# Transformer layer with attention and ternary squared-ReLU feed-forward by seven-product matrix multiplication

A Trainium2 kernel in raw Bass for eight cores, and a series of changes to it. Each change is traced through the code, then its result is given.

In the main loop the kernel forms each block matrix product from seven smaller products taken in `ORDER`, accumulated on TensorE into PSUM banks that `BANK` assigns, and combined by vector and scalar ops in per-step `run` callbacks. `pieces` turns each result into the seven operand combinations, stored as a high part and a low part through a ring of staging buffers to HBM. `Prog` keeps one instruction queue per engine; `op` gives every marked op a count on its engine's semaphore and, outside TensorE, a wait that leaves at most the directly preceding op unfinished. The main loop runs over units (step, product): `load_chunks` and `load_b` fetch operands on the sync queue, `product` issues the matmuls, and side work such as the `y1t` transposes and the ternary weights is pumped in between. Buffers are handed over through token lists such as `srce_free`, `misc_free`, `yin_free` and `cell_free`.

## The inputs

The reference program's inputs, by name, type and shape, before any split over the cores:

~~~text
L0_attn_hidden_states: float32 [8, 2048, 2048]
L0_attn_w_qkv: float32 [6144, 2048]
L0_attn_b_qkv: float32 [6144]
L0_attn_w_out: float32 [2048, 2048]
L0_attn_b_out: float32 [2048]
L0_ffn_w_fc: float32 [5120, 2048]
L0_ffn_w_proj: float32 [2048, 5120]
~~~

## The kernel

This version passes the check below. Parts that the changes do not touch are left out, as marked.

~~~python
import contextlib
import numpy as np
import concourse.bass as bass
import concourse.mybir as mybir
from concourse.bass_utils import run_bass_kernel_spmd
F32 = mybir.dt.float32
BF16 = mybir.dt.bfloat16
FP16 = mybir.dt.float16
FP8 = mybir.dt.float8e4
AL = mybir.AluOpType
AF = mybir.ActivationFunctionType
AX = mybir.AxisListType
KB = 1024
ENGINES = ("sync", "gpsimd", "scalar", "vector", "tensor")
ENGSEM = {"vector": "sV", "scalar": "sA", "gpsimd": "sG", "tensor": "sP"}
ORDER = (1, 6, 7, 5, 2, 3, 4)
BANK = {1: 0, 2: 0, 6: 1, 5: 1, 3: 1, 7: 2, 4: 2}
OPENS = (1, 6, 7)
SLICED = (1, 2, 4, 5, 7, 6, 3)
TERN_A = {1: 0, 2: 1, 4: 3, 5: 4, 6: 5, 7: 6, 3: 7}
TERN_B = {1: 0, 2: 2, 3: 3, 5: 4, 6: 5, 7: 6, 4: 7}
EPS = 1e-5
INV_SQRT_H = float(1.0 / np.sqrt(np.float32(2048.0)))
INV_N = 1.0 / 10485760.0
class Prog:
# ... lines 26 to 29 left out
    def op(self, eng, fn, waits=(), mark=True):
        tok = None
        waits = list(waits)
        if mark:
            sem = ENGSEM[eng]
            n = self.total.get(sem, 0)
            if eng != "tensor" and n > 1:
                waits.append((sem, n - 1))
            self.total[sem] = n + 1
            tok = (sem, n + 1)
        self.queue[eng].append((fn, [t for t in waits if t is not None],
                                (tok[0], 1) if mark else None))
        return tok
# ... lines 43 to 47 left out
    def finalize(self):
        nc = self.nc
        handles = {}
        with contextlib.ExitStack() as stack:
            for name in self.total:
                handles[name] = stack.enter_context(nc.semaphore(name))
# ... lines 54 to 71 left out
def build_core():
    nc = bass.Bass("TRN2", target_bir_lowering=False)
    def ext(name, shape):
        return nc.dram_tensor(name, shape, F32, kind="ExternalInput").ap()
# ... lines 76 to 83 left out
    out_hbm = nc.dram_tensor("out", [2048, 2048], F32, kind="ExternalOutput").ap()
    def scratch(name, shape, dt=BF16):
        return nc.dram_tensor(name, shape, dt).ap()
# ... lines 87 to 99 left out
    AREA = 204 * KB
    base = (nc.sbuf_top - AREA) & ~31
    regions = []
    def region(name, off, size):
        assert off + size <= AREA, (name, off)
        ap = nc.alloc_sbuf_tensor_at(name, [128, size // 2], BF16, offset=base + off).ap()
        regions.append((off, size, ap))
    def at(off, n, dt, of=None):
        size = 4 if dt == F32 else 1 if dt == FP8 else 2
        for r_off, r_size, ap in regions:
            if of is not None and of != r_off:
                continue
            if r_off <= off and off + n * size <= r_off + r_size:
                part = ap[:, (off - r_off) // 2:(off - r_off + n * size) // 2]
                return part if dt == BF16 else part.bitcast(dt)
        raise AssertionError((off, n))
    idn = nc.alloc_sbuf_tensor("idn", [128, 128], F32).ap()
    ones = nc.alloc_sbuf_tensor("ones", [128, 128], F32).ap()
    bqkv = nc.alloc_sbuf_tensor("bqkv_sb", [128, 48], F32).ap()
    absacc = nc.alloc_sbuf_tensor("absacc", [128, 80], F32).ap()
    st = nc.alloc_sbuf_tensor("st", [128, 128], F32).ap()
    bn = nc.alloc_sbuf_tensor("bn", [128, 384], F32).ap()
    assert nc.sbuf_base <= base, (nc.sbuf_base, base)
    RINV, RS1, NMR1, RS2, NMR2, MV = 0, 16, 32, 48, 64, 80
    CEPS, CABS, CMEAN, CTHR, CNTHR, CS, MCOL = 82, 83, 85, 87, 89, 91, 92
    def col(c, n=1):
        return st[:, c:c + n]
# ... lines 127 to 143 left out
    pb = [nc.alloc_psum_tensor("pb%d" % i, [128, 512], F32).ap() for i in range(8)]
    P = Prog(nc)
    P.op("gpsimd", lambda e: e.memset(idn, 0.0))
    t_idn = P.op("gpsimd", lambda e: e.affine_select(
        out=idn, in_=idn, compare_op=AL.not_equal, fill=1.0, base=0,
        pattern=[[-1, 128]], channel_multiplier=1), waits=[("sG", P.total["sG"])])
    P.op("gpsimd", lambda e: e.memset(ones, 1.0))
    t_const = P.op("gpsimd", lambda e: e.memset(col(CEPS), EPS))
# ... lines 152 to 161 left out
    def stage_store(i, n, outs_ins, waits, held=()):
        toks = None
        for out, in_ in outs_ins:
            toks = P.dma("gpsimd", out, in_, "dG%d" % i, waits=waits)
        for k in range(i, i + n):
            stage_free[k] = [toks] + list(held)
        return toks
    def all_stages():
        return [t for free in stage_free for t in free]
    def engines_now():
        return [(x, P.total[x]) for x in ("sV", "sA", "sG")]
# ... lines 173 to 181 left out
    sum_half = [at(SUM0 + KB * i, 256, F32) for i in range(4)]
    def stage_place(kind, width, hi_dt, key, store_aps, parts=2):
        def place(p):
            i, free = stage_take()
            raw = STG0 + 2 * KB * i
            if kind == "A":
                vh = at(raw, 1024, hi_dt).rearrange("p (a h c) -> p a h c", a=parts, h=2)[:, :, 0, :]
                vl = at(raw, 1024, BF16).rearrange("p (a h c) -> p a h c", a=parts, h=2)[:, :, 1, :]
            else:
                vh = at(raw, 2 * width, hi_dt)[:, 0:width]
                vl = at(raw, 2 * width, BF16)[:, width:2 * width]
            def commit(t):
                stored(key, stage_store(i, 1, store_aps(p, at(raw, 2 * width, BF16)), [t]))
            return vh, vl, free, commit
        return place
    def pieces(src, toks, kind, place, buf, split=False):
        (s11, s12, s21, s22), (t11, t12, t21, t22) = src, toks
        us = 0.69 if buf[0].shape[1] == 512 else 0.43
        def arith(out, a, b, op, waits):
            return P.op("vector", lambda e: e.tensor_tensor(out, a, b, op=op), waits=waits)
        def high(p, ap, waits):
            vh, vl, free, commit = place(p)
            if kind == "A" and len(vh.shape) == 3:
                ap = ap.rearrange("p (a c) -> p a c", a=vh.shape[1])
            t = P.op("scalar", lambda e: e.activation(vh, ap, AF.Copy), waits=waits + free)
            return ap, vh, vl, t, commit
        def low(h):
            ap, vh, vl, t, commit = h
            t = P.op("vector", lambda e: e.tensor_tensor(vl, ap, vh, op=AL.subtract), waits=[t])
            commit(t)
            return t
        b1, b3, b2, b4 = buf
        if kind == "A":
            first = (s21, s22, AL.add, [t21, t22])
            third = (s11, s21, AL.subtract, [t11, t21])
            plain = ((1, s11, t11), (2, s12, t12), (4, s22, t22))
            names = (5, 7, 6, 3)
        else:
            first = (s12, s11, AL.subtract, [t12, t11])
            third = (s22, s12, AL.subtract, [t22, t12])
            plain = ((1, s11, t11), (2, s21, t21), (3, s22, t22))
            names = (5, 7, 6, 4)
        m1 = arith(b1, *first)
        h0 = high(*plain[0][:2], [plain[0][2]])
        h1 = high(*plain[1][:2], [plain[1][2]])
        low(h0)
        m3 = arith(b3, *third)
        h2 = high(*plain[2][:2], [plain[2][2]])
        low(h1)
        if kind == "A":
            m2 = arith(b2, b1, s11, AL.subtract, [m1])
        else:
            m2 = arith(b2, s22, b1, AL.subtract, [m1, t22])
        yield 5 * us
        h3 = high(names[0], b1, [m1])
        low(h2)
        m4 = arith(b4, plain[1][1], b2, AL.subtract, [m2])
        h4 = high(names[1], b3, [m3])
        low(h3)
        h5 = high(names[2], b2, [m2])
        low(h4)
        yield 4 * us
        h6 = high(names[3], b4, [m4])
        low(h5)
        if split:
            yield "split"
        t = low(h6)
        yield 2 * us
        return t
    def run_all(gen):
        try:
            while True:
                next(gen)
        except StopIteration as e:
            return e.value
    def to_b(dst, kt):
        def aps(p, sl):
            return [(dst[p - 1, :, kt * 1024:(kt + 1) * 1024], sl)]
        return aps
    def to_a_tokens(dst, kt):
        def aps(p, sl):
            return [(dst[:, p - 1, :, kt * 512:(kt + 1) * 512].rearrange("q p c -> p q c"),
                     sl.rearrange("p (q c) -> p q c", q=2))]
        return aps
    def to_a_rows(dst, kt):
        def aps(p, sl):
            return [(dst[:, p - 1, :, kt * 256:(kt + 1) * 256].rearrange("j p c -> p j c"),
                     sl.rearrange("p (j c) -> p j c", j=4))]
# ... lines 270 to 273 left out
    class Task:
        def __init__(self, keys, src, body, src_wait=None, load_eng="gpsimd"):
# ... lines 276 to 278 left out
            self.loaded = None
        def load(self):
            if self.loaded is None:
                i = srcp_pos[0]
# ... lines 283 to 294 left out
    def blocks_of(i):
        return [srcp[i][:, 512 * k:512 * (k + 1)] for k in range(4)]
    def task_step():
        t = tasks[0]
        if t.gen is None:
            t.start()
            if len(tasks) > 1 and tasks[1].loaded is None and (
                    tasks[1].src_wait is None or tasks[1].src_wait in done):
                if srcp_free[srcp_pos[0]] is not None:
                    tasks[1].load()
# ... lines 305 to 315 left out
    def pump(us):
        credit[0] = min(credit[0] + us, 3 * us)
        while tasks and credit[0] > 0:
            credit[0] -= task_step()
# ... lines 320 to 324 left out
        def body(i, tok):
            t = yield from pieces(blocks_of(i), [tok] * 4, kind,
                                  stage_place(kind, 512, BF16, key, store_aps), sums)
            return [t, (ENGSEM["scalar"], P.total["sA"])]
        return body
    def prep_task(kind, src, key, store_aps, last, eng="gpsimd"):
        return Task([key] if last else [], src, prep_body(kind, key, store_aps), load_eng=eng)
    def x_tasks():
        return [prep_task("B", xt_in[1, kt], ("x", 1), to_b(xs, kt), kt == 7) for kt in range(8)]
# ... lines 334 to 337 left out
        def body(i, tok):
            t = P.op("scalar", lambda e: e.activation(
                srcp[i], srcp[i], AF.Abs, accum_out=absacc[:, c:c + 1]), waits=[tok])
            abs_tok[0] = t
            yield 2.2
            return [t]
# ... lines 344 to 347 left out
    def tern_stats(w):
# ... lines 349 to 351 left out
        def part2():
            t1 = P.op("tensor", lambda e: e.matmul(
                pb[7][:, 0:1], ones, col(CABS + w), start=True, stop=True),
                waits=[t, t_const] + misc_free[1])
            t2 = P.op("vector", lambda e: e.tensor_scalar(
                col(CMEAN + w), pb[7][:, 0:1], INV_N, EPS, op0=AL.mult, op1=AL.max), waits=[t1])
            misc_free[1] = [t2]
            P.op("vector", lambda e: e.tensor_single_scalar(
                col(CTHR + w), col(CMEAN + w), 0.7, op=AL.mult), waits=[t2])
            t3 = P.op("vector", lambda e: e.tensor_single_scalar(
                col(CNTHR + w), col(CMEAN + w), -0.7, op=AL.mult), waits=[t2])
            thr_tok[w] = t3
            if w == 1:
                t4 = P.op("vector", lambda e: e.tensor_tensor(
                    col(CS), col(CMEAN), col(CMEAN), op=AL.mult), waits=[t2])
                t5 = P.op("vector", lambda e: e.tensor_tensor(
                    col(CS), col(CS), col(CMEAN + 1), op=AL.mult), waits=[t4])
                thr_tok[1] = t5
        later(2, part2)
    def tern_task(w, src, key, kind, dst_q, last):
        def body(i, tok):
            a, fa = stage_take()
            q = at(STG0 + 2 * KB * a, 2048, FP8)
            t1 = P.op("vector", lambda e: e.tensor_scalar(
                q, srcp[i], col(CNTHR + w), None, op0=AL.is_lt, saturate=False), waits=[tok, thr_tok[w]] + fa)
            t2 = P.op("vector", lambda e: e.scalar_tensor_tensor(
                q, srcp[i], col(CTHR + w), q, op0=AL.is_gt, op1=AL.subtract, saturate=False), waits=[t1])
            b, fb = stage_take()
            s = at(STG0 + 2 * KB * b, 2048, FP8)
            q11, q12, q21, q22 = [q[:, 512 * k:512 * (k + 1)] for k in range(4)]
            s1, s2, s3, s4 = [s[:, 512 * k:512 * (k + 1)] for k in range(4)]
            def arith(out, x, y, op, waits):
                return P.op("vector", lambda e: e.tensor_tensor(out, x, y, op=op, saturate=False), waits=waits)
            if kind == "A":
                t3 = arith(s1, q21, q22, AL.add, [t2] + fb)
                arith(s3, q11, q21, AL.subtract, [])
                t4 = arith(s2, s1, q11, AL.subtract, [t3])
                t5 = arith(s4, q12, s2, AL.subtract, [t4])
            else:
                t3 = arith(s1, q12, q11, AL.subtract, [t2] + fb)
                arith(s3, q22, q12, AL.subtract, [])
                t4 = arith(s2, q22, s1, AL.subtract, [t3])
                t5 = arith(s4, q21, s2, AL.subtract, [t4])
            stored(key, stage_store(a, 1, [(dst_q[0], q.rearrange("p (r c) -> p r c", r=4))], [t2], [t5]))
            stored(key, stage_store(b, 1, [(dst_q[1], s.rearrange("p (r c) -> p r c", r=4))], [t5]))
            yield 6.0
            return [t2]
        return Task([key] if last else [], src, body)
    def tern_fc(quad, kg):
        d = fcs[quad][:, :, kg * 512:(kg + 1) * 512]
        return tern_task(0, wfc_in[quad, kg], ("fc", quad), "A",
# ... lines 403 to 411 left out
    def later(n, fn):
        deferred.append((unit_no[0] + n, fn))
# ... lines 414 to 426 left out
    def softmax_task(qb, kt):
        def body(i, tok):
            e0 = srcp[i]
            t = None
            for r in range(2):
                t = P.op("vector", lambda e, r=r: e.tensor_tensor(
                    e0[:, 1024 * r:1024 * (r + 1)], e0[:, 1024 * r:1024 * (r + 1)], rm[qb],
                    op=AL.subtract), waits=[tok] + mb_tok[qb])
            t = P.op("scalar", lambda e: e.activation(e0, e0, AF.Exp, scale=INV_SQRT_H), waits=[t])
            if kt == 0:
                g = P.op("gpsimd", lambda e: e.tensor_tensor(
                    racc, e0[:, 0:1024], e0[:, 1024:2048], op=AL.add), waits=[t] + racc_free[0])
            else:
                g = P.op("gpsimd", lambda e: e.tensor_tensor(
                    racc, racc, e0[:, 0:1024], op=AL.add), waits=[t, ("sG", P.total["sG"])])
                g = P.op("gpsimd", lambda e: e.tensor_tensor(
                    racc, racc, e0[:, 1024:2048], op=AL.add), waits=[g])
            yield 2.4
            c = blocks_of(i)
            t2 = yield from pieces((c[0], c[2], c[1], c[3]), [t] * 4, "A", stage_place(
                "A", 512, FP16, ("e", qb), to_a_tokens(es[qb], kt)), sums)
            if kt == 7:
                later(3, lambda: row_sums(qb, g))
            return [t2, g, (ENGSEM["scalar"], P.total["sA"])]
        return Task([("e", qb)] if kt == 7 else [], ss[qb, kt], body, src_wait=("s", qb))
    def row_sums(qb, g):
        t = None
        for c in range(8):
            t = P.op("tensor", lambda e, c=c: e.matmul(
                pb[6][:, c:c + 1], racc[:, 128 * c:128 * (c + 1)], ones[:, 0:1],
                start=True, stop=True), waits=([g] + misc_free[0]) if c == 0 else (),
                mark=(c == 7))
        racc_free[0] = [t]
        t2 = P.op("vector", lambda e: e.reciprocal(col(RINV + 8 * qb, 8), pb[6][:, 0:8]), waits=[t])
        misc_free[0] = [t2]
        rinv_tok[qb] = t2
        done.add(("rinv", qb))
    def max_part1(qb):
        t = None
        for c in range(8):
            b = 6 + c // 4
            t = P.op("tensor", lambda e, c=c, b=b: e.transpose(
                pb[b][:, 128 * (c % 4):128 * (c % 4 + 1)], rm[qb][:, 128 * c:128 * (c + 1)], idn),
                waits=[rm_tok[qb], t_idn] + misc_free[b - 6], mark=(c % 4 == 3))
            if c % 4 == 3:
                m = P.op("vector", lambda e, b=b, c=c: e.tensor_reduce(
                    col(MCOL + 4 * (b - 6), 4), pb[b].rearrange("p (c k) -> p c k", c=4),
                    axis=AX.X, op=AL.max), waits=[t])
                misc_free[b - 6] = [m]
        for c in range(8):
# ... lines 477 to 480 left out
    def max_part2(qb, m, tp):
        toks = []
        for b in (6, 7):
            t = P.op("tensor", lambda e, b=b: e.matmul(
                pb[b], ones, racc[:, 512 * (b - 6):512 * (b - 5)], start=True, stop=True),
                waits=[m, t_const] + misc_free[b - 6])
            t2 = P.op("scalar", lambda e, b=b: e.copy(
                rm[qb][:, 512 * (b - 6):512 * (b - 5)], pb[b]), waits=[t, tp])
            misc_free[b - 6] = [t2]
            toks.append(t2)
# ... lines 491 to 500 left out
    def cadd(p, g, tok, c, bias):
        s = state[g]
        x, y, w = pb[3 * g], pb[3 * g + 1], pb[3 * g + 2]
        b0, b1 = bias if bias else (None, None)
        def add3(out, bank, b, sb_ap, waits):
            if b is None:
                return P.op("vector", lambda e: e.tensor_tensor(out, bank, sb_ap, op=AL.add),
                            waits=waits)
            return P.op("vector", lambda e: e.scalar_tensor_tensor(
                out, bank, b, sb_ap, op0=AL.add, op1=AL.add), waits=waits + [t_bqkv])
        if p == 1:
            s["t1"] = P.op("scalar", lambda e: e.copy(c[1], x), waits=[tok] + srce_free[g])
            bank_ok[(g, 0)] = [s["t1"]]
        elif p == 6:
            s["u2"] = add3(c[2], y, b1, c[1], [tok, s["t1"]] + srce_free[g])
            bank_ok[(g, 1)] = [s["u2"]]
        elif p == 7:
            s["p7"] = tok
        elif p == 5:
            t = add3(c[3], y, b1, c[1], [tok])
            bank_ok[(g, 1)] = [t]
            s["c22"] = P.op("vector", lambda e: e.tensor_tensor(c[3], w, c[3], op=AL.add),
                            waits=[t, s["p7"]])
            bank_ok[(g, 2)] = [s["c22"]]
        elif p == 3:
            s["c12"] = add3(c[1], y, b0, c[1], [tok])
            bank_ok[(g, 1)] = [s["c12"]]
        elif p == 4:
            s["c21"] = P.op("vector", lambda e: e.tensor_tensor(c[2], w, c[2], op=AL.add),
                            waits=[tok])
            bank_ok[(g, 2)] = [s["c21"]]
    def c11_copy(g, tok, c, bias):
        s = state[g]
        if bias:
            s["c11"] = P.op("scalar", lambda e: e.activation(
                c[0], pb[3 * g], AF.Identity, bias=bias[0]), waits=[tok, t_bqkv])
        else:
            s["c11"] = P.op("scalar", lambda e: e.copy(c[0], pb[3 * g]), waits=[tok])
        bank_ok[(g, 0)] = [s["c11"]]
    def to_operand(kind, key, place, bias_of=None):
# ... lines 541 to 554 left out
    def to_scores(qb, kt_of, first):
        def run(p, g, tok):
# ... lines 557 to 560 left out
            if p == 4:
                s = state[g]
                a = srce_all[g]
                toks = [s["c11"], s["c12"], s["c21"], s["c22"]]
                t = P.dma("gpsimd", ss[qb, kt_of(g)], a, "dS%d" % g, waits=toks)
                stored(("s", qb), t)
                if first and g == 0:
                    m = P.op("vector", lambda e: e.tensor_tensor(
                        rm[qb], a[:, 0:1024], a[:, 1024:2048], op=AL.max), waits=toks + rm_guard)
                else:
                    m = P.op("vector", lambda e: e.tensor_tensor(
                        rm[qb], rm[qb], a[:, 0:1024], op=AL.max), waits=toks + [rm_tok[qb]])
                    m = P.op("vector", lambda e: e.tensor_tensor(
                        rm[qb], rm[qb], a[:, 1024:2048], op=AL.max), waits=[m])
                rm_tok[qb] = m
                srce_free[g] = [t, m]
# ... lines 577 to 585 left out
    def row_scale(rt, rs, nmr):
# ... lines 587 to 591 left out
        t = P.op("vector", lambda e: e.scalar_tensor_tensor(
            col(nmr + rt), col(MV), -1.0, col(rs + rt), op0=AL.mult, op1=AL.mult), waits=[t])
        mv_free[0] = t
        return t
# ... lines 596 to 599 left out
    def to_rows(tile_of, scale_of, c_waits, finish):
        def run(p, g, tok):
# ... lines 602 to 604 left out
            def fold(i, j, ap, t):
                y = tile_of(g, i, j)
                return P.op("vector", lambda e: e.scalar_tensor_tensor(
                    y, ap, scale_of(g, i), y, op0=AL.mult, op1=AL.add), waits=[t] + c_waits(g, i))
            if p == 2:
                t = fold(0, 0, pb[3 * g], tok)
# ... lines 611 to 620 left out
        return run
    def out_step(qb, qh, ob):
        loaded = {}
        got = {}
# ... lines 625 to 641 left out
        def finish(g, i, j, t):
            jt = 2 * qh + g
            rt = qb * 8 + i * 4 + jt
            stats(rt, 2 * ob + j, yt[g][i][:, 512 * j:512 * (j + 1)], t)
            got[(g, i)] = got.get((g, i), 0) + 1
            if got[(g, i)] == 2:
                r0 = rows_of(qb, i, jt)
                t = P.dma("gpsimd", yraw[r0:r0 + 128, ob * 1024:(ob + 1) * 1024], yt[g][i],
                          "dW%d%d" % (g, i), waits=[t])
                yt_free[g][i] = [t, bn_tok[rt]]
                stored(("y", qb, qh), t)
                if ob == 1:
                    ln1_tok[rt] = row_scale(rt, RS1, NMR1)
                    if (g, i) == (1, 1):
                        done.add(("y", qb, qh))
                        later(2, lambda: add_y1t(qb, qh))
        run = to_rows(lambda g, i, j: yt[g][i][:, 512 * j:512 * (j + 1)], lambda g, i: col(RINV + qb * 8 + i * 4 + 2 * qh + g),
                      lambda g, i: [loaded[(g, i)], rinv_tok[qb]], finish)
        return begin, begin2, run
    bout_free = [[]]
    yin = [at(RM0 + 4 * KB * i, 1024, F32) for i in range(2)]
    ycp = [at(RM0 + 8 * KB + 2 * KB * i, 512, F32) for i in range(2)]
    yin_free = [[], []]
    ycp_free = [[]]
    y1t_queue = []
    y1t_no = [0]
    y1t_at = {"load": None, "norm": None}
    def add_y1t(sb, qh):
        for kt in range(8):
            y1t_queue.append(dict(sb=sb, qh=qh, kt=kt, slot=y1t_no[0] % 2))
            y1t_no[0] += 1
    def y1t_load(y):
        sb, qh, kt, i = y["sb"], y["qh"], y["kt"], y["slot"]
        v = yin[i].rearrange("p (r i c) -> p r i c", r=4, i=2)
        for r in range(4):
            r0 = rows_of(sb, r // 2, 2 * qh + r % 2)
            src = yraw[r0:r0 + 128, :].rearrange("p (i c) -> p i c", i=2)[
                :, :, 128 * kt:128 * kt + 128]
            y["tok"] = P.dma("sync", v[:, r], src, "dI%d" % i,
                             waits=(yin_free[i] + when(("y", sb, qh))) if r == 0 else ())
    def y1t_norm(y):
        t = yin[y["slot"]]
        for r in range(4):
            rt = y["sb"] * 8 + (r // 2) * 4 + 2 * y["qh"] + r % 2
            y["ok"] = P.op("scalar", lambda e, r=r, rt=rt: e.activation(
                t[:, 256 * r:256 * (r + 1)], t[:, 256 * r:256 * (r + 1)], AF.Identity,
                bias=col(NMR1 + rt), scale=col(RS1 + rt)), waits=[y["tok"], ln1_tok[rt]])
    def y1t_turn(y):
        sb, qh, kt = y["sb"], y["qh"], y["kt"]
        key = ("y1", sb)
        v = yin[y["slot"]].rearrange("p (r i c) -> p r i c", r=4, i=2)
        pt = None
        for i in range(2):
            for r in range(4):
                pt = P.op("tensor", lambda e, i=i, r=r: e.transpose(
                    pb[6 + i][:, 128 * r:128 * (r + 1)], v[:, r, i, :], idn),
                    waits=([y["ok"], t_idn] + misc_free[i]) if r == 0 else (), mark=(r == 3))
            cp = P.op("scalar", lambda e, i=i: e.copy(ycp[i], pb[6 + i]),
                      waits=[pt] + ycp_free[0])
            misc_free[i] = [cp]
        yin_free[y["slot"]] = [pt]
        c = [ycp[0][:, 0:256], ycp[0][:, 256:512], ycp[1][:, 0:256], ycp[1][:, 256:512]]
        def aps(p, sl):
            d = y1s[sb, p - 1, :, kt * 1024:(kt + 1) * 1024].rearrange("p (h c) -> p h c", h=2)
            return [(d[:, :, 256 * qh:256 * qh + 256], sl.rearrange("p (h c) -> p h c", h=2))]
        x = run_all(pieces(c, [cp] * 4, "B", stage_place("B", 256, FP16, key, aps), sum_half))
        ycp_free[0] = [x, (ENGSEM["scalar"], P.total["sA"])]
        if qh == 1 and kt == 7:
            done.add(key)
    def pump_y1t(n):
        for _ in range(n):
            if y1t_at["norm"]:
                y1t_turn(y1t_at["norm"])
            y1t_at["norm"] = None
            nxt = y1t_queue.pop(0) if y1t_queue else None
            if nxt:
                y1t_load(nxt)
            if y1t_at["load"]:
                y1t_norm(y1t_at["load"])
            y1t_at["norm"], y1t_at["load"] = y1t_at["load"], nxt
    def ensure_any(key):
        while key not in done:
            if y1t_queue or y1t_at["load"] or y1t_at["norm"]:
                pump_y1t(1)
            else:
                assert tasks, key
                task_step()
    def to_hidden(sb, quad):
        def run(p, g, tok):
            c = srce[g]
            s = state[g]
            cadd(p, g, tok, c, None)
            def act(i, name):
                s[name] = P.op("vector", lambda e: e.scalar_tensor_tensor(
                    c[i], c[i], 0.0, c[i], op0=AL.max, op1=AL.mult), waits=[s[name]])
            if p == 2:
                c11_copy(g, tok, c, None)
                act(0, "c11")
            elif p == 5:
                act(3, "c22")
            elif p == 3:
                act(1, "c12")
            elif p == 4:
                act(2, "c21")
                t = run_all(pieces([c[0], c[2], c[1], c[3]],
                                   [s["c11"], s["c21"], s["c12"], s["c22"]], "A", stage_place(
                                       "A", 512, BF16, ("h", sb),
                                       to_a_rows(hs[sb], 2 * quad + g), 4), sums))
                srce_free[g] = [t, (ENGSEM["scalar"], P.total["sA"])]
        return run
    SRCE2 = 162 * KB
    zt_off = [178 * KB + 2 * KB * k for k in range(7)] + [140 * KB]
    zt_free = [[[] for _ in range(4)] for _ in range(2)]
    a2_off = (192 * KB, 152 * KB, 120 * KB)
    B2_AT = [10 * KB * k for k in range(12)] + [142 * KB, 130 * KB]
    def ffn2_step(sb, jt):
        loaded = {}
# ... lines 759 to 778 left out
            r0 = rows_of(sb, i, jt)
            n = row_scale(rt, RS2, NMR2)
            for k in range(4):
                a = P.op("scalar", lambda e, i=i, k=k, rt=rt: e.activation(
                    zt[i][k], zt[i][k], AF.Identity, bias=col(NMR2 + rt), scale=col(RS2 + rt)),
                    waits=[n])
                t = P.dma("gpsimd", out_hbm[r0:r0 + 128, 512 * k:512 * (k + 1)], zt[i][k],
                          "dO%d%d" % (i, k), waits=[a])
                zt_free[i][k] = [t]
        run = to_rows(lambda g, i, j: zt[i][2 * g + j], lambda g, i: col(CS),
                      lambda g, i: [loaded[(i, 2 * g)], loaded[(i, 2 * g + 1)], thr_tok[1]], finish)
        return begin, begin2, run
    main_regions = list(regions)
    regions.clear()
    for k in range(14):
        region("bw%d" % k, B2_AT[k], 10 * KB)
    for k in range(3):
        region("aw%d" % k, a2_off[k], 10 * KB)
    for g in range(2):
        region("cw%d" % g, SRCE2 + 8 * KB * g, 8 * KB)
    for k in range(8):
        region("z%d" % k, zt_off[k], 2 * KB)
    srce2 = [[at(SRCE2 + 8 * KB * g + 2 * KB * k, 512, F32) for k in range(4)] for g in range(2)]
    zt = [[at(zt_off[4 * i + k], 512, F32) for k in range(4)] for i in range(2)]
    b2 = {(p, d): at(B2_AT[2 * i + d], 10240, FP8) for i, p in enumerate(ORDER) for d in range(2)}
    a2 = [at(a2_off[k], 5120, BF16) for k in range(3)]
    regions[:] = main_regions
    steps = []
    def full_a(slot, g, kt, hl, dt=BF16):
        return at(slot, 4096, dt)[:, kt * 512 + hl * 256 + g * 128:kt * 512 + hl * 256 + g * 128 + 128]
    def full_b(slot, kt, hl, dt=BF16):
        return at(slot, 8192, dt)[:, kt * 1024 + hl * 512:kt * 1024 + hl * 512 + 512]
    def step(kind, akey, asrc, bkey, bsrc, run, begin=None, begin2=None, budget=0.0, y1t=0,
             ahi=BF16, bhi=BF16, after=None):
        steps.append(dict(kind=kind, akey=akey, asrc=asrc, bkey=bkey, bsrc=bsrc, run=run,
                          begin=begin, begin2=begin2, budget=budget, y1t=y1t, ahi=ahi, bhi=bhi, after=after))
    def bias_cols(quad):
        return lambda g: (bqkv[:, 4 * quad + g:4 * quad + g + 1],
                          bqkv[:, 4 * quad + 2 + g:4 * quad + 2 + g + 1])
    for qb in range(2):
        for sb in range(2):
            for qh in range(2):
                last = (sb, qh) == (1, 1)
                def after(qb=qb):
                    done.add(("s", qb))
                    later(3, lambda: max_part1(qb))
                step("full", ("k", sb), lambda p, sb=sb, qh=qh: ks[sb, qh, p - 1], ("q", qb),
                     lambda p, qb=qb: qs[qb, p - 1],
                     to_scores(qb, lambda g, sb=sb, qh=qh: sb * 4 + qh * 2 + g, (sb, qh) == (0, 0)),
                     budget=6.0, after=after if last else None)
    for ob in range(2):
        for sb in range(2):
            for qh in range(2):
                last = (sb, qh) == (1, 1)
                step("full", ("v", sb), lambda p, sb=sb, qh=qh: vs[sb, qh, p - 1], ("wo", ob),
                     lambda p, ob=ob: wos[ob, p - 1],
                     to_operand("B", ("u", ob),
                                lambda g, ob=ob, sb=sb, qh=qh: to_b(us[ob], sb * 4 + qh * 2 + g)),
                     budget=6.0, after=(lambda ob=ob: done.add(("u", ob))) if last else None)
    for ob in range(2):
        for qb in range(2):
            for qh in range(2):
                begin, begin2, run = out_step(qb, qh, ob)
                step("full", ("e", qb), lambda p, qb=qb, qh=qh: es[qb, qh, p - 1], ("u", ob),
                     lambda p, ob=ob: us[ob, p - 1], run, begin=begin, begin2=begin2,
                     budget=0.0, y1t=1.4 if ob else 0, ahi=FP16)
    for sb in range(2):
        for quad in range(10):
            step("fc", ("fc", quad), lambda p, quad=quad: fcs[quad, TERN_A[p]], ("y1", sb),
                 lambda p, sb=sb: y1s[sb, p - 1], to_hidden(sb, quad), budget=2.4, y1t=0.5 if sb == 0 else 0,
                 bhi=FP16,
                 after=(lambda sb=sb: done.add(("h", sb))) if quad == 9 else None)
    for sb in range(2):
        for jt in range(4):
            begin, begin2, run = ffn2_step(sb, jt)
            step("pr", ("h", sb), lambda p, sb=sb, jt=jt: hs[sb, jt, p - 1], ("pr", 1),
                 lambda p: None, run, begin=begin, begin2=begin2)
    n_abs = [(wfc_in[q, k], 4 * q + k) for q in range(10) for k in range(4)] + \
        [(wpr_in[d, k], 40 + 20 * d + k) for d in range(2) for k in range(20)]
    def abs_group(w):
        return [abs_task(src, c, ("abs", w) if c == 40 * w + 39 else None)
                for src, c in n_abs[40 * w:40 * w + 40]]
    def stats_task(w):
        def body(i, tok):
            tern_stats(w)
            yield 0.5
            return []
# ... lines 866 to 912 left out
    def raw_ahead(k):
        while len(loaded_raw) < min(k, len(order)):
# ... lines 915 to 919 left out
            i = len(loaded_raw) % 3
            loaded_raw.append((i, P.dma("sync", srcp[i], src, "dR%d" % i, waits=raw_free[i])))
    next_raw = [0]
    def raw_next():
# ... lines 924 to 926 left out
        return loaded_raw[k]
    def raw_done(i, toks):
        raw_free[i] = toks
        raw_ahead(next_raw[0] + 2)
# ... lines 931 to 961 left out
    for n in range(2 * len(groups)):
# ... lines 963 to 1015 left out
        def add(out, p, b, x, waits):
            if b is None:
                return P.op("vector", lambda e: e.tensor_tensor(out, pb[p - 1], x, op=AL.add),
                            waits=[u[p]] + waits)
            return P.op("vector", lambda e: e.scalar_tensor_tensor(
                out, pb[p - 1], b, x, op0=AL.add, op1=AL.add), waits=[u[p], t_bqkv] + waits)
        t1 = P.op("scalar", lambda e, c=c: e.copy(c[1], pb[0]), waits=[u[1]] + free)
        bank_of_free[1] = [t1]
        if gen:
# ... lines 1025 to 1063 left out
    late_credit = [0.0]
    def late_loads():
        for t in late[:2]:
            i = srcp_pos[0]
            if t.loaded is None and srcp_free[i] is not None:
                srcp_pos[0] ^= 1
                t.loaded = (i, P.dma("sync", srcp[i], t.src, "dT%d" % i, waits=srcp_free[i]),
                            unit_no[0])
                srcp_free[i] = None
    def late_step():
        late_loads()
        t = late.pop(0)
        i, tok, _ = t.loaded
        srcp_free[i] = run_all(t.body(i, tok))
        for k in t.keys:
            done.add(k)
        late_loads()
    def late_pump(us):
        late_loads()
        late_credit[0] = min(late_credit[0] + us, 12.0)
        while late and us > 0 and late_credit[0] > 0 and unit_no[0] - late[0].loaded[2] >= 3:
            late_credit[0] -= 6.0
            late_step()
    units = [(i, n) for i in range(len(steps)) for n in range(7)]
    cell_free = [[used[(2 * len(groups) - 2, SLICED[-1])]] for _ in range(3)]
    cell_free += [[pe_end] for _ in range(3)]
    chunks = []
    ring = ring2 = 0
    for u, (i, n) in enumerate(units):
        s = steps[i]
        p = ORDER[n]
        if s["kind"] == "full":
            ring = (ring + ring % 2) % 6
            chunks.append((u, 0, [ring, ring + 1], A0 + 4 * KB * ring, 4096, 0, 3))
            ring = (ring + 2) % 6
        elif s["kind"] == "fc":
            chunks.append((u, 0, [ring], A0 + 4 * KB * ring, 2048, 0, 6))
            ring = (ring + 1) % 6
        else:
# ... lines 1103 to 1112 left out
    def load_chunks(u):
        while next_chunk[0] < len(chunks):
            cu, c, cells, off, n, part, look = chunks[next_chunk[0]]
            if cu > u + look or any(cell_busy[k] for k in cells):
                return
            i, m = units[cu]
            s = steps[i]
            if s["akey"] not in done:
                if cu > u + 1:
                    return
                ensure_any(s["akey"])
            src = s["asrc"](ORDER[m])
            waits = [t for k in cells for t in cell_free[k]] + when(s["akey"])
            chunk_tok[(cu, c)] = P.dma(
                "sync", a2[off] if s["kind"] == "pr" else at(off, n, FP8 if s["kind"] == "fc" else BF16),
                src, "dA%d" % cells[0], waits=waits)
            for k in cells:
                cell_busy[k] = True
            next_chunk[0] += 1
    b_tok = {}
    b_free = {p: [used[(2 * len(groups) - 1, p)]] for p in ORDER}
    def load_b(i, p):
        s = steps[i]
        ensure_any(s["bkey"])
        b_tok[p] = [P.dma("sync", at(bslots16[p], 8192, BF16), s["bsrc"](p), "dB%d" % p,
                          waits=b_free.get(p, []) + when(s["bkey"]))]
# ... lines 1139 to 1142 left out
    def product(u):
# ... lines 1144 to 1149 left out
        for x in parts:
            _, c, cells, off, width, part, _ = x
            for g in range(2):
# ... lines 1153 to 1171 left out
                for k, (lhs, rhs) in enumerate(ops):
# ... lines 1173 to 1175 left out
                    if k == 0:
                        waits = [chunk_tok[(u, c)]]
                        if c == 0:
                            waits += b_tok[(p, g) if s["kind"] == "pr" else p]
                            waits += bank_ok.get((g, BANK[p]), [])
                    t = P.op("tensor", lambda e, lhs=lhs, rhs=rhs, bank=bank,
                             go=(first and opens), end=(end and x is parts[-1]): e.matmul(
# ... lines 1183 to 1191 left out
    load_chunks(0)
    for p in ORDER:
        first = bpiece[(p, 0)]
        load_half(qs[0, p - 1], ("q", 0), p, 1, used[(2 * len(groups) - 1, p)])
        b_tok[p] = [first, bpiece[(p, 7)]]
    for u in range(len(units)):
        i, n = units[u]
        s = steps[i]
        unit_no[0] = u
        run_deferred()
        if s["kind"] == "pr" and n == 0 and steps[i - 1]["kind"] == "fc":
            for g in range(2):
                srce[g] = srce2[g]
        if n == 0 and s["kind"] == "fc" and steps[i - 1]["kind"] == "full":
            for g in range(2):
                srcp_free[g] = yt_free[g][0] + yt_free[g][1]
            late.extend([tern_pr(d, k) for d in range(2) for k in range(20)])
        if n == 0 and s["kind"] == "fc" and steps[i + 1]["kind"] == "pr":
            while late:
                late_step()
            cell_free[6] = yin_free[0] + yin_free[1] + ycp_free[0]
            cell_free[7] = srcp_free[0] + srcp_free[1]
        load_chunks(u)
        if n == 0 and s["akey"][0] == "e" and steps[i - 1]["akey"][0] == "v":
            assert not tasks
            now = engines_now()
            bout_free[0] = now
            for g in range(2):
                yt_free[g] = [now, now]
            yin_free[:] = [now, now]
            ycp_free[0] = now
        p, toks = product(u)
        b_free[p] = [toks[1]]
        nxt = steps[i + 1] if i + 1 < len(steps) else None
        if nxt is not None and nxt["bkey"] != s["bkey"]:
            if nxt["kind"] == "fc" and s["kind"] == "full":
                for q in ORDER[:4] if n == 3 else ORDER[n:n + 1] if n > 3 else ():
                    load_b(i + 1, q)
            elif nxt["kind"] != "pr":
                load_b(i + 1, p)
            elif n < 6:
                for k in range(14):
                    if (10 * k + 9) // 16 == n:
                        load_b2(k, [toks[1]])
        if p == 4:
            finish_begun()
        for g in range(2):
            s["run"](p, g, toks[g])
        if n == 6 and s["after"]:
            s["after"]()
        if n == 0 and s["begin"]:
            s["begin"]()
        if n == 2 and s["begin2"]:
            s["begin2"]()
        if nxt is not None and nxt["kind"] == "pr" and s["kind"] == "fc" and n == 6:
            tail = [toks[1]] + engines_now() + all_stages() + cell_free[7]
            for k in range(14):
                if (10 * k + 9) // 16 >= 6:
                    load_b2(k, tail if k >= 12 else [toks[1]])
            cell_free[8] = [toks[1]]
            cell_busy[8] = False
            for k in range(4):
                zt_free[0][k] = tail
                zt_free[1][k] = tail
            for g in range(2):
                srce_free[g] = tail
        if s["kind"] == "fc":
            changing = s["bkey"] != steps[i + 1]["bkey"] or (s["bkey"] != steps[i - 1]["bkey"] and n < 4)
            late_pump(0.0 if changing else s["budget"])
        elif s["kind"] == "full":
            pump(s["budget"])
        if s["kind"] != "pr":
            y1t_due[0] += s["y1t"]
            if y1t_due[0] >= 1:
                y1t_due[0] -= 1
                pump_y1t(1)
        if u + 1 < len(units):
            load_chunks(u + 1)
    finals = [("dO%d%d" % (i, k), P.total["dO%d%d" % (i, k)]) for i in range(2) for k in range(4)]
    P.op("sync", lambda e: e.nop(), waits=finals, mark=False)
    P.finalize()
    return nc
_NC_CACHE = []
def kernel(L0_attn_hidden_states, L0_attn_w_qkv, L0_attn_b_qkv, L0_attn_w_out,
# ... lines 1276 to 1307 left out
~~~

## The check

Each version is built for the chip and then run in the instruction-level simulator with its race detector on. The run must end, and the outputs must be finite and agree with the reference within bounds. A version can fail by a data race (a PSUM bank conflict among them), a semaphore race, a deadlock, NaN or inf, wrong values, a read of memory that it has not written, or a refusal by the build. The simulator fills memory that was never written with NaN and refuses most reads of bytes that still belong to an earlier tile.

## Change 1, to the kernel above

~~~diff
--- before.py
+++ after.py
@@ -732,11 +732,12 @@
             s = state[g]
             cadd(p, g, tok, c, None)
             def act(i, name):
-                s[name] = P.op("vector", lambda e: e.scalar_tensor_tensor(
-                    c[i], c[i], 0.0, c[i], op0=AL.max, op1=AL.mult), waits=[s[name]])
+                t = P.op("scalar", lambda e: e.activation(c[i], c[i], AF.Relu), waits=[s[name]])
+                s[name] = P.op("scalar", lambda e: e.activation(c[i], c[i], AF.Square), waits=[t])
             if p == 2:
-                c11_copy(g, tok, c, None)
-                act(0, "c11")
+                t = P.op("scalar", lambda e: e.activation(c[0], pb[3 * g], AF.Relu), waits=[tok])
+                bank_ok[(g, 0)] = [t]
+                s["c11"] = P.op("scalar", lambda e: e.activation(c[0], c[0], AF.Square), waits=[t])
             elif p == 5:
                 act(3, "c22")
             elif p == 3:
~~~

In `to_hidden` the squared ReLU moves from one vector op to a scalar Relu followed by a scalar Square, and `c[0]` is now produced straight from `pb[3 * g]` without `c11_copy`. Two things are to be checked: whether every vector read of `c[i]` in `pieces` is ordered behind the Square that writes it, and whether the Relu into `c[0]`, which names only `tok`, follows the previous readers of that buffer.

`pieces` receives `[c[0], c[2], c[1], c[3]]` with the tokens of c11, c21, c12 and c22. Each is now the `sA` count of a Square, which itself waits on its Relu's `t`. `m1` waits `[t21, t22]` and `m3` waits `[t11, t21]`. `m2` reads s11 on `[m1]` alone but stands behind `m3` in the vector queue. `m4` reads s12, which is `c[2]`, on `[m2]` alone; ahead of it `low(h0)` waits for `h0`, a scalar op queued after all four Squares. ScalarE is strict FIFO, so that count covers every Square.

The old readers of `c[0]` are in `srce_free[g]`. Product 1 comes first in `ORDER` and product 2 fifth; for product 1 `cadd` queues a scalar copy with `waits=[tok] + srce_free[g]`. The Relu into `c[0]` follows on that same scalar queue, so it is past that wait. `bank_ok[(g, 0)] = [t]` names the Relu, which is the op that reads the bank, since the Square touches only `c[0]`. The next product 1 therefore opens the bank after the read.

Verdict: it passes the check.

Result: the version passed the check.

## Change 2, to the kernel above

~~~diff
--- before.py
+++ after.py
@@ -791,7 +791,7 @@
     main_regions = list(regions)
     regions.clear()
     for k in range(14):
-        region("bw%d" % k, B2_AT[k], 10 * KB)
+        region("bw%d" % k, 10 * KB * k, 10 * KB)
     for k in range(3):
         region("aw%d" % k, a2_off[k], 10 * KB)
     for g in range(2):
@@ -800,7 +800,7 @@
         region("z%d" % k, zt_off[k], 2 * KB)
     srce2 = [[at(SRCE2 + 8 * KB * g + 2 * KB * k, 512, F32) for k in range(4)] for g in range(2)]
     zt = [[at(zt_off[4 * i + k], 512, F32) for k in range(4)] for i in range(2)]
-    b2 = {(p, d): at(B2_AT[2 * i + d], 10240, FP8) for i, p in enumerate(ORDER) for d in range(2)}
+    b2 = {(p, d): at(10 * KB * (2 * i + d), 10240, FP8) for i, p in enumerate(ORDER) for d in range(2)}
     a2 = [at(a2_off[k], 5120, BF16) for k in range(3)]
     regions[:] = main_regions
     steps = []
~~~

The fourteen `b2` weight tiles are placed at consecutive multiples of 10 KB instead of at the offsets listed in `B2_AT`. Two things are to be checked: whether the waits that `load_b2` carries for tiles 12 and 13 cover every earlier user of the bytes they now occupy, and whether all fourteen tiles stay disjoint from the `a2`, `srce2` and `zt` tiles live beside them.

`(10 * k + 9) // 16` is at least 6 for k = 9 to 13, so tiles 12 and 13 load in the last unit before the "pr" steps, and both get `tail`. That list holds `toks[1]`, `engines_now()`, `all_stages()` and `cell_free[7]`. Tile 13 keeps its 130 KB offset. Tile 12 moves from 142 KB to 120 KB, bytes that the same block hands over on `cell_free[8] = [toks[1]]`; `tail` contains that token, so the earlier users are covered.

Tile 12 is 10240 FP8 bytes, 120 to 130 KB. `a2_off` ends in `120 * KB`, and `a2[2]` is 5120 BF16 values: exactly the same 10 KB. `region` checks only the end of the area, and `at` returns the first match, `bw12`, for `a2[2]` too.

After `load_b2` issues tile 12's load, the block sets `cell_busy[8] = False`. The `load_chunks` call that reaches cell 8 issues its DMA on `cell_free[8]` and `when(s["akey"])`. Neither names the completion of tile 12's load, so two DMAs write `bw12` unordered, over weights that the products still need.

Verdict: it fails with a data race.

Result: the version failed with a data race.

~~~text
RaceCondition: Single-core race (core 0)
WRITE(bw12_70) without proper synchronization with prior op WRITE(bw12_70) that updates dP12 to 16, but this WRITE only waited on dP12 >= 0. Both are SDMA packets (numbered per (queue, engine) ring, over the whole run, in the order their producers registered them): prior is packets on HWDGE queue of SP (qSPDynamicHW) engines 0,1,2,3,4,5,6,7,8,9,10,11,12,13,14,15 (#786 on engine 0); current is packets on HWDGE queue of SP (qSPDynamicHW) engines 0,1,2,3,4,5,6,7,8,9,10,11,12,13,14,15 (#788 on engine 0): same ring (engine 0), but no packet from #786 up to (not including) #788 carries DMB or WB, an [cut]
[cut]
~~~

## Change 3, to the kernel above

~~~diff
--- before.py
+++ after.py
@@ -696,16 +696,18 @@
                 pt = P.op("tensor", lambda e, i=i, r=r: e.transpose(
                     pb[6 + i][:, 128 * r:128 * (r + 1)], v[:, r, i, :], idn),
                     waits=([y["ok"], t_idn] + misc_free[i]) if r == 0 else (), mark=(r == 3))
-            cp = P.op("scalar", lambda e, i=i: e.copy(ycp[i], pb[6 + i]),
-                      waits=[pt] + ycp_free[0])
+        c, toks = [], []
+        for i in range(2):
+            h = yin[y["slot"]][:, 512 * i:512 * (i + 1)]
+            cp = P.op("scalar", lambda e, h=h, i=i: e.copy(h, pb[6 + i]), waits=[pt])
             misc_free[i] = [cp]
-        yin_free[y["slot"]] = [pt]
-        c = [ycp[0][:, 0:256], ycp[0][:, 256:512], ycp[1][:, 0:256], ycp[1][:, 256:512]]
+            c += [h[:, 0:256], h[:, 256:512]]
+            toks += [cp, cp]
         def aps(p, sl):
             d = y1s[sb, p - 1, :, kt * 1024:(kt + 1) * 1024].rearrange("p (h c) -> p h c", h=2)
             return [(d[:, :, 256 * qh:256 * qh + 256], sl.rearrange("p (h c) -> p h c", h=2))]
-        x = run_all(pieces(c, [cp] * 4, "B", stage_place("B", 256, FP16, key, aps), sum_half))
-        ycp_free[0] = [x, (ENGSEM["scalar"], P.total["sA"])]
+        x = run_all(pieces(c, toks, "B", stage_place("B", 256, FP16, key, aps), sum_half))
+        yin_free[y["slot"]] = [x, (ENGSEM["scalar"], P.total["sA"])]
         if qh == 1 and kt == 7:
             done.add(key)
     def pump_y1t(n):
~~~

`y1t_turn` now copies the transposed banks back into the `yin` slot they came from instead of into `ycp`, and `pieces` reads them there. Two things are to be checked: whether both scalar copies into the slot start only after all eight transposes have read it, and whether the new `yin_free` entry covers every vector and scalar reader before `y1t_load` refills the slot.

The loop issues four transposes for i = 0 and four for i = 1, each marked at `r == 3`. The copies now stand after that loop, so the `pt` in `waits=[pt]` is the token of the eighth transpose. The Trainium skill, "TensorE: Matmul & The Clock Gate", states that matmuls complete in program order, so this token covers all eight reads of the slot. The slot holds 1024 fp32 values and each copy fills 512, so the halves are disjoint. `misc_free[i] = [cp]` releases each bank after its only reader.

In `pieces`, `m1` waits on the first copy and `m3` on both; `m4` reads s21 on `[m2]` but follows `m3` in the vector queue. The last vector op is the `low(h6)` returned as `x`, behind every vector read of the slot, and `P.total["sA"]` counts every `high` and both copies. `yin_free[y["slot"]]` holds both tokens. `y1t_load` waits on it for `r == 0`, and the other three loads are issued behind that wait on the sync queue. No refill starts before the last reader has finished.

Verdict: it passes the check.

Result: the version passed the check.

## Change 4, on top of change 3

~~~diff
--- before.py
+++ after.py
@@ -706,8 +706,8 @@
         def aps(p, sl):
             d = y1s[sb, p - 1, :, kt * 1024:(kt + 1) * 1024].rearrange("p (h c) -> p h c", h=2)
             return [(d[:, :, 256 * qh:256 * qh + 256], sl.rearrange("p (h c) -> p h c", h=2))]
-        x = run_all(pieces(c, toks, "B", stage_place("B", 256, FP16, key, aps), sum_half))
-        yin_free[y["slot"]] = [x, (ENGSEM["scalar"], P.total["sA"])]
+        x = run_all(pieces(c, [cp] * 4, "B", stage_place("B", 256, FP16, key, aps), sum_half))
+        ycp_free[0] = [x, (ENGSEM["scalar"], P.total["sA"])]
         if qh == 1 and kt == 7:
             done.add(key)
     def pump_y1t(n):
~~~

In `y1t_turn`, `pieces` receives the last `cp` token for all four blocks, and its completion tokens are recorded in `ycp_free[0]` instead of `yin_free[y["slot"]]`. Two things are to be checked: whether the last `cp` alone orders readers behind both copies into the `yin` slot, and whether the `yin_free` wait in `y1t_load` holds the refill until the slot's transposes and `pieces` reads have finished.

The two copies are queued on ScalarE as i = 0, then i = 1, and after the loop `cp` is the second one's `sA` count. ScalarE's queue is strict FIFO, so reaching that count means the first copy has finished as well. `[cp] * 4` therefore orders the reads in `pieces`.

`y1t_load` for `r == 0` waits on `yin_free[i] + when(("y", sb, qh))`. With the assignment gone from `y1t_turn`, the printed value of `yin_free` stays `[now, now]`, counts taken at the first "e" step before any slot was loaded. The new tokens go to `ycp_free[0]`, which no copy waits on here.

Slots alternate by `y1t_no[0] % 2`, so kt = 0 and kt = 2 both use slot 0. Two pumps after the load of kt = 0, `pump_y1t` queues its turn and then loads kt = 2 into the same bytes. That load waits on nothing from `dI0`, nor on the transposes, copies or `pieces`. Both loads sit on the sync queue, but the Trainium skill, "DMA: Bandwidth & Descriptors", says a shared queue does not order two DMAs' writes. The refill races the first load's write.

Verdict: it fails with a data race.

Result: the version failed with a data race.

~~~text
RaceCondition: Single-core race (core 0)
WRITE(rm_57) without proper synchronization with prior op WRITE(rm_57) that updates dI0 to 16, but this WRITE only waited on dI0 >= 0. Both are SDMA packets (numbered per (queue, engine) ring, over the whole run, in the order their producers registered them): prior is packets on HWDGE queue of SP (qSPDynamicHW) engines 0,1,2,3,4,5,6,7,8,9,10,11,12,13,14,15 (#433 on engine 0); current is packets on HWDGE queue of SP (qSPDynamicHW) engines 0,1,2,3,4,5,6,7,8,9,10,11,12,13,14,15 (#443 on engine 0): same ring (engine 0), but no packet from #433 up to (not including) #443 carries DMB or WB, and a bi [cut]
[cut]
~~~
